# A change to a kernel

A Trainium2 kernel in raw Bass. Each change is traced through the code before it is run; then its result is given, and at the end why.

## The inputs

From the reference program:

~~~python
kernel_name = 'mk_lm_tower_d2_tok_ids512_r4_0f3d0c'
~~~

The reference program's inputs, by name, type and shape:

~~~text
x: int32 [4, 512]
L0_tok_emb_table: float32 [16, 89]
L0_tok_proj_w: float32 [528, 39]
L0_tok_proj_b: float32 [39]
L0_attn_W_q: float32 [8, 128, 64]
L0_attn_W_k: float32 [8, 128, 64]
L0_attn_W_v: float32 [8, 128, 64]
L0_attn_W_o: float32 [8, 64, 128]
L0_ffn_router_w: float32 [128, 4]
L0_ffn_router_b: float32 [4]
L0_ffn_enc_w1: float32 [4, 128, 256]
L0_ffn_enc_b1: float32 [4, 256]
L0_ffn_enc_w2: float32 [4, 256, 256]
L0_ffn_enc_b2: float32 [4, 256]
L0_ffn_enc_g: float32 [4, 256]
L0_ffn_enc_beta: float32 [4, 256]
L0_ffn_attn_in_w: float32 [4, 256, 768]
L0_ffn_attn_in_b: float32 [4, 768]
L0_ffn_attn_out_w: float32 [4, 256, 256]
L0_ffn_attn_out_b: float32 [4, 256]
L0_ffn_lstm_wi_f: float32 [4, 256, 1024]
L0_ffn_lstm_wh_f: float32 [4, 256, 1024]
L0_ffn_lstm_b_f: float32 [4, 1024]
L0_ffn_lstm_wi_b: float32 [4, 256, 1024]
L0_ffn_lstm_wh_b: float32 [4, 256, 1024]
L0_ffn_lstm_b_b: float32 [4, 1024]
L0_ffn_sig_w1: float32 [4, 512, 256]
L0_ffn_sig_b1: float32 [4, 256]
L0_ffn_sig_w2: float32 [4, 256, 256]
L0_ffn_sig_b2: float32 [4, 256]
L0_ffn_tan_w1: float32 [4, 512, 256]
L0_ffn_tan_b1: float32 [4, 256]
L0_ffn_tan_w2: float32 [4, 256, 256]
L0_ffn_tan_b2: float32 [4, 256]
L0_ffn_dec_w1: float32 [4, 256, 256]
L0_ffn_dec_b1: float32 [4, 256]
L0_ffn_dec_w2: float32 [4, 256, 128]
L0_ffn_dec_b2: float32 [4, 128]
L0_ffn_dec_g: float32 [4, 128]
L0_ffn_dec_beta: float32 [4, 128]
L1_attn_A_log: float32 [64]
L1_attn_B_mat: float32 [64, 128]
L1_attn_C_mat: float32 [128, 64]
L1_attn_D_vec: float32 [128]
L1_attn_dt_w: float32 [1, 128]
L1_attn_dt_b: float32 [1]
L1_attn_gamma: float32 [128]
L1_attn_beta: float32 [128]
L1_ffn_W1: float32 [128, 128]
L1_ffn_b1: float32 [128]
L1_ffn_W2: float32 [128, 128]
L1_ffn_b2: float32 [128]
~~~

## The kernel

This version passes the check below. Parts that the changes do not touch are left out, as marked.

~~~python
import concourse.bass as bass
from concourse import mybir
from contextlib import ExitStack
import numpy as np
F32 = mybir.dt.float32
BF16 = mybir.dt.bfloat16
F32R = mybir.dt.float32r
I32 = mybir.dt.int32
ALU = mybir.AluOpType
ACT = mybir.ActivationFunctionType
AX = mybir.AxisListType
P = 128
B, S, D = 4, 512, 128
TOK = B * S
TILES = TOK // P
# ... lines 16 to 24 left out
E, DM, NH, DH = 4, 256, 16, 16
# ... lines 26 to 29 left out
    at, out = 0, {}
# ... lines 31 to 35 left out
ATT, ATT_W = columns(("aow", KH * DM), ("wi", 2 * KH * G4))
POST, POST_W = columns(("sw1", 2 * KH * DM), ("tw1", 2 * KH * DM), ("sw2", KH * DM), ("tw2", KH * DM),
                       ("dw1", KH * DM), ("dw2", KH * D))
COLS = {n: KH * i for i, n in enumerate(("eb1", "eg", "ebeta", "qb", "kb", "aob", "sb1", "tb1", "sb2", "tb2", "db1"))}
BLOCKS = G4 // P
COLS["lb"] = KH * len(COLS)
COLS_W = COLS["lb"] + 2 * BLOCKS
# ... lines 43 to 61 left out
class Core:
    def __init__(self, nc, ctx):
        self.nc, self.ctx = nc, ctx
        self.bank = [ctx.enter_context(nc.psum_tensor(f"bank{i}", [P, 512], F32)) for i in range(8)]
        self.h = self.sb(ctx, "h", [P, TILES, D])
        self.xn = self.sb(ctx, "xn", [P, TILES, D])
        self.xT = self.sb(ctx, "xT", [P, TOK])
        self.ident = self.sb(ctx, "ident", [P, P])
        self.route = self.sb(ctx, "route", [P, TILES, E])
    def sb(self, ctx, name, shape, dt=F32):
        return ctx.enter_context(self.nc.sbuf_tensor(name, shape, dt))
    def sems(self, tag, names):
        made = [self.stage.enter_context(self.nc.semaphore(f"{tag}_{n}")) for n in names.split()]
        self.made += made
        return made
    def run(self, stage, d):
        self.made = []
        with ExitStack() as self.stage:
            stage(self, d)
            clear_signals(self.nc, self.made)
def embed(core, d):
    nc = core.nc
    half = BF // 2 * VOCAB
    with ExitStack() as ctx:
# ... lines 86 to 103 left out
        loaded, zeroed, placed, cast, hot, dft_done, squared, summed, mag_ready, enc_done, enc_ready, h_done, h_kept = \
            core.sems("em", "loaded zeroed placed cast hot dft squared summed mag enc encr h kept")
        with nc.Block() as block:
            @block.sync
            def _(sp):
# ... lines 109 to 114 left out
                sp.dma_start(table[:, 0:D_EMB], d["emb_table"]).then_inc(placed, 16)
                sp.dma_start(bias[:, D_EMB:D], d["proj_b"].unsqueeze(0)).then_inc(placed, 16)
# ... lines 117 to 140 left out
            def _(pe):
# ... lines 142 to 154 left out
                pe.wait_ge(placed, 32)
# ... lines 156 to 174 left out
def layer_norm(core, tag):
    nc = core.nc
    with ExitStack() as ctx:
# ... lines 178 to 184 left out
        with nc.Block() as block:
# ... lines 186 to 201 left out
            def _(act):
                act.wait_ge(var_done, 1)
                nc.scalar.activation(std[:], var[:], ACT.Sqrt).then_inc(std_done, 1)
                for g in range(4):
                    act.wait_ge(turned, g + 1)
                    nc.scalar.activation(core.xT[:, g * 512:(g + 1) * 512], core.bank[g][:], ACT.Copy).then_inc(kept, 1)
# ... lines 208 to 215 left out
def causal_attention(core, d):
# ... lines 217 to 223 left out
    with ExitStack() as ctx:
# ... lines 225 to 254 left out
        with nc.Block() as block:
# ... lines 256 to 265 left out
            def _(pe):
                def project(i):
# ... lines 268 to 270 left out
                    if n < 2 * PAIRS_IN:
                        side, n = divmod(n, PAIRS_IN)
                        nc.tensor.matmul(bank[i % 8][:], w[:, side, n * P:(n + 1) * P], core.xT[:, b * S:(b + 1) * S],
                                         start=True, stop=True).then_inc(projected, 1)
                    else:
                        t = b * BT + n - 2 * PAIRS_IN
                        nc.tensor.matmul(bank[i % 8][:], core.xT[:, t * P:(t + 1) * P], w[:, 2], start=True,
                                         stop=True).then_inc(projected, 1)
                def score(u):
# ... lines 280 to 283 left out
                    lo, hi = qt * P, (qt + 1) * P
                    for head in range(2):
                        rows = slice(head * ADK, (head + 1) * ADK)
                        nc.tensor.matmul(bank[SCORE_BANKS[u % 2][head]][:, 0:hi], qT[rows, n, b * S + lo:b * S + hi],
                                         kT[rows, n, b * S:b * S + hi], start=True, stop=False)
                    for part in range(2):
                        for head in range(2):
                            rows = slice(head * ADK, (head + 1) * ADK)
                            last = nc.tensor.matmul(bank[SCORE_BANKS[u % 2][head]][:, lo:hi], fold16[rows, part, 0],
                                                    fold16[rows, part, 1], start=False, stop=part == 1)
                    last.then_inc(scored, 1)
                def turn(pair, piece):
# ... lines 296 to 306 left out
                    for head in range(2):
                        for kt in range(BT):
# ... lines 309 to 311 left out
                            for qt in range(kt, BT):
                                lo = at + (qt - kt) * P
                                last = nc.tensor.transpose(bank[TURN_BANKS[piece]][:, lo:lo + P],
# ... lines 315 to 341 left out
                for step in range(ALL + 1):
# ... lines 343 to 345 left out
                    if step > 0:
                        turn(step - 1, A0)
                        turn(step - 1, B0)
                        turn(step - 1, A13)
# ... lines 350 to 352 left out
                    if step > 0:
                        turn(step - 1, B13)
                        turn(step - 1, AB2)
# ... lines 356 to 366 left out
            def _(dve):
# ... lines 368 to 415 left out
                for b in range(B):
                    dve.wait_ge(o_mm, b + 1)
                    hb = core.h[:, b * BT:(b + 1) * BT]
                    nc.vector.tensor_tensor(hb, bank[b][:].rearrange("p (t d) -> p t d", d=D), hb, ALU.add
                                            ).then_inc(o_kept, 1)
            @block.scalar
            def _(act):
                def keep_projection(i):
                    act.wait_ge(projected, i + 1)
                    scale = float(ADK) ** -0.5 if projection(i)[1] < PAIRS_IN else 1.0
                    nc.scalar.activation(projected_to(i), bank[i % 8][:], ACT.Copy, scale=scale).then_inc(kept_a, 1)
# ... lines 427 to 436 left out
                def keep_turned(pair, piece):
# ... lines 438 to 440 left out
                    nc.scalar.activation(pT[:, pair % 2, piece], bank[TURN_BANKS[piece]][:], ACT.Copy
                                         ).then_inc(turn_kept_a, 1)
                def keep_values(pair):
                    b, n = divmod(pair, PAIRS_IN)
                    act.wait_ge(valued, pair + 1)
                    nc.scalar.activation(qT[:, n, b * S:(b + 1) * S], bank[6][:], ACT.Copy).then_inc(out_kept, 1)
# ... lines 447 to 464 left out
def router(core, d):
    nc = core.nc
    with ExitStack() as ctx:
# ... lines 468 to 476 left out
        with nc.Block() as block:
# ... lines 478 to 482 left out
            def _(pe):
                pe.wait_ge(loaded, 32)
                for t in range(TILES):
                    last = nc.tensor.matmul(core.bank[0][:, t * E:(t + 1) * E], core.xT[:, t * P:(t + 1) * P], rw[:],
# ... lines 487 to 510 left out
def experts_encode(core, d):
    nc, bank = core.nc, core.bank
    with ExitStack() as ctx:
# ... lines 514 to 539 left out
        def weight(s, name, part, lo, n):
            width = {"ew1": DM, "ew2": DM, "qkv": 3 * DM}[name]
            at = ENC[name] + part * width + lo
# ... lines 543 to 549 left out
        with nc.Block() as block:
            @block.sync
            def _(sp):
                def load_expert(e):
                    half = e % 2
                    for lo, hi, signal in ((0, ENC["ew2"], ew1_in), (ENC["ew2"], ENC["qkv"], ew2_in),
                                           (ENC["qkv"], ENC_W, qkv_in)):
                        sp.dma_start(w[:, half, lo:hi], d["w_encode"][e, :, lo:hi]).then_inc(signal[half], 16)
                        if lo == 0:
                            sp.dma_start(cols[:, half], d["cols"][e]).then_inc(vectors_in[half], 16)
                            for n, name in enumerate(("eb2", "vb")):
# ... lines 561 to 589 left out
            def _(pe):
                def encode1(b):
# ... lines 592 to 595 left out
                    for m in range(KH):
                        nc.tensor.matmul(bank[m][:], weight(b, "ew1", 0, m * P, P), core.xT[:, b % B * S:(b % B + 1) * S],
# ... lines 598 to 719 left out
            def _(act):
# ... lines 721 to 730 left out
                def first_part(b, side):
# ... lines 732 to 734 left out
                    nc.scalar.activation(parts[:, b % 2, side, 0], qk[:, side], ACT.Copy).then_inc(part1[side], 1)
                def second_parts(b):
                    for side in (1, 0):
                        act.wait_ge(rested[side], b + 1)
                        nc.scalar.activation(parts[:, b % 2, side, 1], rest[:, side], ACT.Copy
# ... lines 740 to 767 left out
ZX_STEPS = 16
SLABS = E * B
PARTS = 3
PIECES, PIECE = 2 * (E // 2) * KH, 2 * G4
SHARE = 512
SHARES = PIECES * PIECE // SHARE
# ... lines 774 to 783 stand in the diff
    RING_END = RING * BT * S * 2
    with ExitStack() as ctx:
        w = core.sb(ctx, "bw", [P, ATT_W - KH * G4])
        wi = (core.zx_first[:, 0].rearrange("p g n t -> p (g n t)"), w[:, ATT["wi"]:])
        cols = core.sb(ctx, "bcols", [P, COLS_W])
# ... lines 789 to 798 left out
        on = core.xn[:, 0:BT * NH * DH // D].rearrange("p t d -> p (t d)").rearrange(
            "p (t h r) -> p t h r", t=BT, h=NH)
        oT = core.xT[:, 0:KH * S].rearrange("p (k n) -> p k n", k=KH)
        aT = core.xT[:, KH * S:2 * KH * S].rearrange("p (k n) -> p k n", k=KH)
        zs = (core.zs_first, core.zx_second[:].rearrange("p w g n t -> p (w g) n t"))
# ... lines 804 to 838 left out
        with nc.Block() as block:
            @block.sync
            def _(sp):
                def load_heads(slab, half):
                    heads = slice(half * NH // 2, (half + 1) * NH // 2)
                    for side, dst in ((0, qp), (1, kp)):
                        for n, pair in enumerate(PAIRS):
# ... lines 846 to 852 left out
                def load_in_weights(e, way):
                    lo, hi = (ATT["wi"] + (way + n) * KH * G4 for n in range(2))
                    sp.dma_start(wi[way], d["w_attend"][e, :, lo:hi]).then_inc(wi_in[way], 16)
                def load_columns(e):
                    sp.dma_start(cols[:], d["cols"][e]).then_inc(cols_in, 16)
                def store_products(slab, way):
                    sp.wait_ge(z_kept, NH * slab + BLOCKS * (way + 1))
# ... lines 860 to 874 left out
                def load_parts(lo, hi):
                    sp.dma_start(core.parts[:, lo:hi], d["wh_parts"][:, lo:hi]).then_inc(parts_in, 16)
                def load_first_products(way):
                    chunk = (0, S // ZX_STEPS - 1)[way]
                    at = chunk * ZX_STEPS * BLOCKS
                    sp.wait_ge(z_stored[way], 16 * (SLABS - 1))
                    for e in range(E):
                        blocks = min(B, SLABS - 1 - e * B)
                        sp.dma_start(core.zx_first[:, way, e * B:e * B + blocks].rearrange("p g n t -> p g (n t)"),
                                     d["zx"][way, e, 0:blocks, :, at:at + ZX_STEPS * BLOCKS].rearrange("b p n -> p b n")
                                     ).then_inc(zx_first_in, 16)
                def copy_first_products(way):
                    chunk = (0, S // ZX_STEPS - 1)[way]
                    sp.wait_ge(z_kept, NH * (SLABS - 1) + BLOCKS * (way + 1))
# ... lines 889 to 897 left out
                for slab in range(SLABS + 1):
# ... lines 899 to 922 left out
                    if 0 < slab < SLABS:
# ... lines 924 to 927 left out
                        if slab % B == 0 and slab < SLABS:
                            sp.wait_ge(z_mm, NH * (slab - 1) + BLOCKS)
# ... lines 930 to 934 left out
                sp.wait_ge(z_mm, NH * (SLABS - 1) + BLOCKS)
# ... lines 936 to 943 left out
            def _(pe):
# ... lines 945 to 1012 left out
                def product(slab, n, k):
                    way, block = divmod(n, BLOCKS)
# ... lines 1015 to 1028 left out
                for j in range(LAST_STEP):
                    slab, at = turned_in(j)
                    made, first, end = products_of(j)
# ... lines 1032 to 1045 left out
                    elif end > first:
                        for k in range(KH):
                            product(made, first, k)
# ... lines 1049 to 1066 left out
                    elif end > first + 1:
                        for k in range(KH):
                            product(made, end - 1, k)
# ... lines 1070 to 1079 left out
            def _(dve):
# ... lines 1081 to 1096 left out
                def keep_product(slab, n):
                    way, block = divmod(n, BLOCKS)
# ... lines 1099 to 1103 left out
                    nc.vector.tensor_scalar(zs[way][:, :, block],
                                            product_bank(slab, n)[:].rearrange("p (c t) -> p c t", t=ZX_STEPS),
# ... lines 1106 to 1109 left out
                for j in range(LAST_STEP + 1):
                    slab, at = turned_in(j)
                    earlier, first_before, end_before = products_of(j - 1)
                    made, first, end = products_of(j)
# ... lines 1114 to 1122 left out
                    if end > first:
                        keep_product(made, first)
# ... lines 1125 to 1136 left out
            def _(pool):
                def split(j):
# ... lines 1139 to 1170 left out
                for j in range(HEADS):
                    split(j)
# ... lines 1173 to 1177 left out
            def _(act):
                def keep_rows(j):
                    act.wait_ge(rows_mm, j + 1)
                    nc.scalar.activation(qp[KROWS:KROWS + 3, j % NH], bank[5][KROWS:KROWS + 3, :], ACT.Copy
# ... lines 1182 to 1188 left out
                def keep_values(g):
# ... lines 1190 to 1192 left out
                    nc.scalar.activation(o[:, g % 4], bank[6][:], ACT.Copy).then_inc(o_kept, 1)
                def keep_divided(slab, k):
# ... lines 1195 to 1197 left out
                    nc.scalar.activation(oT[:, k], turn_bank(slab, k)[:], ACT.Copy).then_inc(oT_kept, 1)
# ... lines 1199 to 1230 left out
CHAINS = ((0, 0), (1, 0), (0, 1), (1, 1))
# ... lines 1232 to 1236 left out
HS_STEPS = 32
TURN = 2 * HS_STEPS
def recurrence(core, d):
    nc, bank = core.nc, core.bank
    chains = len(CHAINS)
    pairs = E // 2
    with ExitStack() as ctx:
        parts = core.parts[:].rearrange("p (w g k n e q c) -> p w g k n e q c", w=2, g=pairs, k=KH, n=PARTS, e=2, q=QUARTERS)
        zx = (core.zx_first, core.zx_second)
        hs = core.sb(ctx, "lhs", [P, 2, 2, KH, E * B, HS_STEPS])
        tz = core.sb(ctx, "ltz", [P, chains, BLOCKS * SLOT])
        half = core.sb(ctx, "lhalf", [P, chains, 2, BLOCKS, ROWS_OF_8])
# ... lines 1249 to 1266 left out
            return core.sems("ls", " ".join(f"{name}{x}" for x in range(chains)))
        (made, turned, paired, summed, gated, multiplied, celled, tanhed, stated, rest1, ready, placed) = (
            four(n) for n in ("made", "turned", "paired", "summed", "gated", "multiplied", "celled", "tanhed", "stated", "rest1",
                              "ready", "placed"))
        zx_in = [core.sems("ls", "zxin00 zxin01"), core.sems("ls", "zxin10 zxin11")]
# ... lines 1272 to 1286 stand in the diff
                with pe.Fori(0, S // PE_STEPS) as turn:
                    for i in range(PE_STEPS):
                        for x, (way, g) in enumerate(CHAINS):
                            pe.wait_ge(ready[x], PE_STEPS * turn + i + 1)
# ... lines 1291 to 1299 left out
                            last.then_inc(made[x], 1)
            @block.vector
            def _(dve):
                def turn_products(x, t):
                    dve.wait_ge(made[x], t + 1)
                    nc.vector.transpose(tz[:, x].rearrange("p (n w) -> p n w", w=SLOT)[:, :, 0:32],
                                        bank[x][:, 0:256].rearrange("p (n c) -> p n c", n=BLOCKS)).then_inc(turned[x], 1)
                def sum_pairs(x, t):
                    dve.wait_ge(placed[x], t + 1)
                    dve.wait_ge(turned[x], t + 1)
                    rows = tz[:, x].rearrange("p (n m r) -> p m n r", n=BLOCKS, r=ROWS_OF_8)
# ... lines 1311 to 1365 left out
            def _(pool):
# ... lines 1367 to 1382 left out
                for way in range(2):
                    for buf in range(2):
                        pool.sem_inc(hs_out[way][buf], 1)
                def keep_state(x, i):
                    way, g = CHAINS[x]
                    at = i % HS_STEPS if way == 0 else HS_STEPS - 1 - i % HS_STEPS
                    out = hs[:, way, i // HS_STEPS % 2, :, 8 * g:8 * g + 8, at]
                    return nc.gpsimd.tensor_tensor(out.rearrange("p k (e b) -> p k e b", e=2), units(gate[:, x, 2]),
                                                   units(tc[:, x]), ALU.mult)
                def place_input(x, i):
                    way, g = CHAINS[x]
                    at = i % ZX_STEPS if way == 0 else ZX_STEPS - 1 - i % ZX_STEPS
                    rows = tz[:, x].rearrange("p (n w) -> p n w", n=BLOCKS)[:, :, 32:32 + ROWS_OF_8]
                    nc.gpsimd.tensor_copy(rows, zx[i // ZX_STEPS % 2][:, way, 8 * g:8 * g + 8, :, at].rearrange(
                        "p r n -> p n r")).then_inc(placed[x], 1)
                for t in range(S):
                    for x, (way, g) in enumerate(CHAINS):
                        if t % ZX_STEPS == 0 and g == 0 and t > 0:
                            chunk = t // ZX_STEPS
                            pool.wait_ge(zx_in[way][chunk % 2], 16 * ((chunk + 1) // 2))
                        if t % HS_STEPS == 1 and g == 0:
                            pool.wait_ge(hs_out[way][t // HS_STEPS % 2], 16 * (t // TURN) + 1)
                        pool.wait_ge(tanhed[x], t + 1)
                        keep_state(x, (t - 1) % TURN)
                        place_input(x, t)
# ... lines 1408 to 1413 stand in the diff
                    for x, (w, g) in enumerate(CHAINS):
                        if w == way:
                            sp.wait_ge(placed[x], steps)
                def store_and_load(turn, more):
                    for c in range(TURN // ZX_STEPS):
                        for way in range(2):
# ... lines 1420 to 1437 stand in the diff
    nc, bank = core.nc, core.bank
    STEPS = E * B
    Y_BANK = 2
    HALVES = B // 2
    IN, OWN, OUT = range(3)
    HIGH, LOW = range(2)
    PRODUCTS = ((HIGH, HIGH), (HIGH, LOW), (LOW, HIGH))
    SPLIT_W = POST["dw2"]
    SPLIT = 512
    BESIDE = 2
    TURN_BANKS = {IN: (4, 5, 3, 4), OUT: (7, 6, 0, 1)}
# ... lines 1449 to 1460 stand in the diff
        gt = core.sb(ctx, "cgt", [P, 4, S])
        g = core.sb(ctx, "cg", [P, KH, S])
        g_parts = core.sb(ctx, "cgparts", [P, 2, KH, S], F32R)
        d1 = core.sb(ctx, "cd1", [P, KH, S])
# ... lines 1465 to 1487 left out
        sg = core.sb(ctx, "ssg", [P, TILES, D])
        hbeta = core.sb(ctx, "shbeta", [P, TILES, D])
        h2 = core.sb(ctx, "sh2", [P, TILES, D])
        mw = core.sb(ctx, "fw", [P, 2, P])
        wm = core.sb(ctx, "fwm", [P, 2, P])
# ... lines 1493 to 1499 stand in the diff
        norm_std = core.sb(ctx, "nstd", [P, 3, TILES])
        norm_rstd = core.sb(ctx, "nrstd", [P, 3, TILES])
        shift = core.sb(ctx, "nshift", [P, TILES])
        (tail_in, masked, wide_ready, a_exp, a_ready, dtu_mm, sig_done, dt_done, da_done, dbu_done, scanned, beta_added,
         y2_mm, normed_beside, centred, h2_done, hb_done, mixed1, acted, mixed2, finished, stored) = core.sems(
            "tl", "in masked wide aexp aready dtumm sig dt da dbu scanned betaadded ymm beside centred h2 hb mix1 acted mix2 "
# ... lines 1506 to 1509 left out
        (hid_mm, hid_kept, gate_mm, gate_kept, product, d1_mm, d1_kept, y_mm,
# ... lines 1511 to 1514 left out
        (mem_in, mem_high, mem_low, sw_high, sw_low, tw_high, tw_low, rest_high, rest_low, hid_high, hid_low, g_high,
         g_low) = core.sems("ea", "memin memhigh memlow swhigh swlow twhigh twlow resthigh restlow hidhigh hidlow ghigh "
                                  "glow")
        sw_in, tw_in, rest_in = core.sems("ea", "sw tw rest")
        dw2_in, vectors_in = (core.sems("ea", f"{n}0 {n}1") for n in ("dw2", "vec"))
        def weight(name, part, k, m):
            at = POST[name] + k * DM + m * P
# ... lines 1522 to 1527 left out
        with nc.Block() as block:
            @block.sync
            def _(sp):
                def load_tail():
                    for dst, src in ((bT, d["B_T"]), (dtw, d["dt_w"]), (alog, d["A_log"]), (cT, d["C_T"]),
                                     (dtb, d["dt_b"].partition_broadcast(P)), (diag, d["D_diag"]),
                                     (gamma, d["gamma"].partition_broadcast(P)), (beta, d["beta"].partition_broadcast(P)),
                                     (mw, d["mix_w"]), (keep, d["tril_T"]), (b1, d["mix_b1"]),
# ... lines 1536 to 1549 stand in the diff
                    sp.dma_start(rows[:, e % 2], d["rows"][e, ROWS["db2"]:ROWS_W].partition_broadcast(P)
                                 ).then_inc(vectors_in[e % 2], 16)
                    sp.dma_start(dw2[:, e % 2], d["w_after"][e, :, SPLIT_W:POST_W]).then_inc(dw2_in[e % 2], 16)
                def load_first_weights(e):
                    load_weights(e, 0, POST["tw1"], sw_in, sw_low, 2)
# ... lines 1555 to 1565 stand in the diff
                load_tail()
                for s in range(2, STEPS):
                    load_states(s)
                    if s % B == 1 and 1 < s // B + 1 < E:
                        e = s // B + 1
                        sp.wait_ge(y_mm, B * (e - 1))
                        sp.wait_ge(summed, BT * B * (e - 1))
                        load_first_weights(e)
                        load_later_weights(e)
                        load_vectors(e)
                for b in range(B):
                    sp.wait_ge(finished, b + 1)
                    sp.dma_start(d["out"].rearrange("(t p) d -> p t d", p=P)[:, b * BT:(b + 1) * BT],
                                 result[:, b * BT:(b + 1) * BT]).then_inc(stored, 16)
# ... lines 1580 to 1592 stand in the diff
                    high, low = (parts[:, part, at:at + SPLIT] for part in (HIGH, LOW))
                    nc.gpsimd.tensor_copy(high, w[:, at:at + SPLIT]).then_inc(high_done, 1)
# ... lines 1595 to 1608 stand in the diff
                def split_decoder_weights(e):
                    if e > 0:
                        pool.wait_ge(d1_mm, KH * B * e)
                    split_columns(POST["dw1"], rest_high, rest_low, 3 * e + 3)
# ... lines 1613 to 1619 stand in the diff
                        split_hidden_weights(s // B)
                        split_gate_weights(s // B)
                pool.wait_ge(tail_in, TAIL_LOADS * 16)
                nc.gpsimd.tensor_copy(dtw_wide[:], dtw[:, 0:1].broadcast_to([P, NST])).then_inc(wide_ready, 1)
                nc.gpsimd.tensor_tensor(wm[:], mw[:], keep[:].unsqueeze(1).broadcast_to([P, 2, P]), ALU.mult
                                        ).then_inc(masked, 1)
                for b in range(B):
                    of = slice(b * BT, (b + 1) * BT)
                    pool.wait_ge(summed, BT * (STEPS - B + b + 1))
                    nc.gpsimd.tensor_tensor(hbeta[:, of], core.h[:, of], beta[:].unsqueeze(1).broadcast_to([P, BT, D]),
                                            ALU.add).then_inc(beta_added, 1)
                for b in range(B):
                    of = slice(b * BT, (b + 1) * BT)
                    pool.wait_ge(h2_done, BT * (b + 1))
                    nc.gpsimd.tensor_tensor(hb[:, of], h2[:, of], b2[:].unsqueeze(1).broadcast_to([P, BT, D]),
                                            ALU.add).then_inc(hb_done, 1)
            @block.tensor
            def _(pe):
                def hidden(s):
                    for m in range(4):
# ... lines 1640 to 1643 left out
                        for k in range(4):
                            if m == 0:
                                pe.wait_ge(mem_low, 4 * s + k + 1)
                            for of_w, of_x in PRODUCTS:
                                last = nc.tensor.matmul(
                                    bank[4 + m][:], weight(("sw1", "tw1")[m // 2], of_w, k, m % 2),
                                    mem_parts[:, s % 2, of_x, k], start=k == 0 and (of_w, of_x) == PRODUCTS[0],
                                    stop=k == 3 and (of_w, of_x) == PRODUCTS[-1])
                        last.then_inc(hid_mm, 1)
# ... lines 1653 to 1682 left out
                def decode2(s):
                    pe.wait_ge(gate_kept, min(4 * (s + 1) + 1, 4 * STEPS))
# ... lines 1685 to 1687 left out
                    for t in range(BT):
                        for k in range(KH):
                            last = nc.tensor.matmul(bank[Y_BANK][:, t * D:(t + 1) * D], d1[:, k, t * P:(t + 1) * P],
                                                    dw2[:, s // B % 2, k * D:(k + 1) * D], start=k == 0,
                                                    stop=k == KH - 1)
                    last.then_inc(y_mm, 1)
                for s in range(STEPS):
# ... lines 1695 to 1700 left out
                def turn(norm, b):
# ... lines 1702 to 1707 left out
                    if norm == IN:
                        if b < 2:
                            pe.wait_ge(hid_kept, 4 * STEPS)
                        elif b == 2:
                            pe.wait_ge(gate_kept, 4 * STEPS)
# ... lines 1713 to 1726 left out
                def steps_and_inputs(b):
                    half = slice(b % 2 * NST, (b % 2 + 1) * NST)
                    x = core.xT[:, b * S:(b + 1) * S]
                    pe.wait_ge(n_kept[IN], b + 1)
                    if b == 0:
                        pe.wait_ge(hid_kept, 4 * STEPS)
                        pe.wait_ge(wide_ready, 1)
                        pe.wait_ge(tail_in, TAIL_LOADS * 16)
                    elif b == 2:
                        pe.wait_ge(d1_kept, KH * STEPS)
                    nc.tensor.matmul(bank[DT_BANKS[b // 2]][half, :], dtw_wide[:], x, start=True, stop=True)
                    nc.tensor.matmul(bank[U_BANKS[b // 2]][half, :], bT[:], x, start=True, stop=True).then_inc(dtu_mm, 1)
                def feed_through(b):
                    if b == 0:
                        pe.wait_ge(n_kept[IN], 2)
                    elif b == 1:
                        pe.wait_ge(y_kept, STEPS)
                    else:
                        pe.wait_ge(n_kept[IN], b + 1)
                    for t in range(BT):
                        at = b * S + t * P
                        nc.tensor.matmul(bank[STATE_BANKS[b]][:, t * D:(t + 1) * D], core.xT[:, at:at + P], diag[:],
# ... lines 1749 to 1756 left out
                def mix1(b):
# ... lines 1758 to 1760 left out
                    nc.tensor.matmul(bank[STATE_BANKS[b]][:], wm[:, 0], core.xT[:, b * S:(b + 1) * S], start=True,
                                     stop=True).then_inc(mixed1, 1)
                def mix2(b):
                    pe.wait_ge(acted, b + 1)
                    for t in range(BT):
                        last = nc.tensor.matmul(bank[TURN_BANKS[OUT][b]][:, t * D:(t + 1) * D],
                                                act_out[:, b, t * P:(t + 1) * P], wm[:, 1], start=True, stop=True)
                    last.then_inc(mixed2, 1)
                decode1(STEPS - 1)
                turn(IN, 0)
                pe.wait_ge(y_kept, STEPS - 1)
                decode2(STEPS - 1)
                turn(IN, 1)
                steps_and_inputs(0)
                turn(IN, 2)
# ... lines 1776 to 1779 left out
                turn(IN, 3)
# ... lines 1781 to 1786 left out
                for half in range(2):
                    for b in (2 * half, 2 * half + 1):
                        turn(OUT, b)
# ... lines 1790 to 1793 left out
            def _(act):
# ... lines 1795 to 1805 left out
                def keep_turned(norm, b):
                    act.wait_ge(n_turned[norm], b + 1)
                    nc.scalar.activation(core.xT[:, b * S:(b + 1) * S], bank[TURN_BANKS[norm][b]][:], ACT.Copy
# ... lines 1809 to 1818 left out
                    act.wait_ge(n_shift[OUT], b + 1 if b < BESIDE else b)
                    for t in range(b * BT, (b + 1) * BT):
                        nc.scalar.activation(core.xn[:, t], h2[:, t], ACT.Identity, scale=norm_rstd[:, OUT, t:t + 1],
                                             bias=shift[:, t:t + 1]).then_inc(n_normed[OUT], 1)
                def bend(b):
# ... lines 1824 to 1836 stand in the diff
                        nc.scalar.activation(hid_parts[:, HIGH, m], bank[4 + m][:], ACT.Relu, bias=bias
                                             ).then_inc(hid_high, 1)
# ... lines 1839 to 1844 stand in the diff
                        act.wait_ge(gate_mm, 4 * s + m + 1)
                        nc.scalar.activation(gt[:, m], bank[(m + 2) % 4][:], (ACT.Sigmoid, ACT.Tanh)[m // 2],
                                             bias=col(s, ("sb2", "tb2")[m // 2], m % 2)).then_inc(gate_kept, 1)
                    if s == 2:
# ... lines 1849 to 1852 left out
                    if s >= STEPS - 2:
                        root_of(IN, s - STEPS + 2)
                decode1(STEPS - 1)
                keep_turned(IN, 0)
                root_of(IN, 2)
                root(STEPS - 1)
# ... lines 1859 to 1886 left out
            def _(dve):
# ... lines 1888 to 1928 left out
                def measure(norm, b):
# ... lines 1930 to 1933 left out
                    else:
                        dve.wait_ge(summed, BT * (STEPS - B + b + 1))
# ... lines 1936 to 1969 left out
                def centre(b):
                    for t in range(BT):
                        nc.vector.scalar_tensor_tensor(
                            out=sg[:, b * BT + t], in0=bank[STATE_BANKS[b]][:, t * D:(t + 1) * D],
                            scalar=norm_mv[:, OWN, b * BT + t, 0:1], in1=gamma[:], op0=ALU.subtract, op1=ALU.mult
                            ).then_inc(centred, 1)
                def add_to_h(b):
# ... lines 1977 to 1979 left out
                    for t in range(b * BT, (b + 1) * BT):
                        nc.vector.scalar_tensor_tensor(out=h2[:, t], in0=sg[:, t], scalar=norm_rstd[:, OWN, t:t + 1],
                                                       in1=hbeta[:, t], op0=ALU.mult, op1=ALU.add).then_inc(h2_done, 1)
# ... lines 1983 to 1988 left out
                def finish(b):
                    of = slice(b * BT, (b + 1) * BT)
                    dve.wait_ge(mixed2, b + 1)
                    dve.wait_ge(hb_done, b + 1)
# ... lines 1993 to 2001 stand in the diff
                        nc.vector.tensor_copy(high, w[:, at:at + SPLIT]).then_inc(sw_high, 1)
                        dve.wait_ge(sw_high, 2 * e + n + 1)
                        nc.vector.tensor_tensor(low, w[:, at:at + SPLIT], high, ALU.subtract).then_inc(sw_low, 1)
                def rest_of_hidden(s, m):
                    dve.wait_ge(hid_high, 4 * s + m + 1)
                    dve.wait_ge(hid_kept, 4 * s + m + 1)
                    nc.vector.tensor_tensor(hid_parts[:, LOW, m], hid[:, m], hid_parts[:, HIGH, m], ALU.subtract
                                            ).then_inc(hid_low, 1)
                def gate(s, m):
# ... lines 2011 to 2013 left out
                    nc.vector.tensor_copy(g_parts[:, HIGH, m], g[:, m]).then_inc(g_high, 1)
                    dve.wait_ge(g_high, KH * s + m + 1)
                    nc.vector.tensor_tensor(g_parts[:, LOW, m], g[:, m], g_parts[:, HIGH, m], ALU.subtract
                                            ).then_inc(g_low, 1)
                split_first_weights(0)
                for k in range(4):
                    dve.wait_ge(mem_high, k + 1)
                    nc.vector.tensor_tensor(mem_parts[:, 0, LOW, k], memT[:, k], mem_parts[:, 0, HIGH, k], ALU.subtract
                                            ).then_inc(mem_low, 1)
# ... lines 2023 to 2025 left out
                for s in range(STEPS):
                    for m in range(4):
                        rest_of_hidden(s, m)
                    if s % B == B - 1 and s < STEPS - 1:
# ... lines 2030 to 2039 left out
                    if s > STEPS - B:
                        measure(IN, s - STEPS + B - 1)
                    if s >= STEPS - 2:
                        normalise(s - STEPS + 2)
                keep_decoded(STEPS - 1)
                normalise(2)
                norm_and_sum(STEPS - 1)
# ... lines 2047 to 2073 left out
def pack(x, **w):
# ... lines 2075 to 2118 left out
    out["w_after"] = n.concatenate([rows(spread(ff[c])) for c in ("sig_w1", "tan_w1")]
                                   + [rows(ff[c]) for c in ("sig_w2", "tan_w2", "dec_w1", "dec_w2")], 2)
    inb = ff["attn_in_b"]
    out["cols"] = n.concatenate(
        [cols(a) for a in (ff["enc_b1"], ff["enc_g"], ff["enc_beta"], inb[:, 0:DM], inb[:, DM:2 * DM],
                           ff["attn_out_b"], ff["sig_b1"], ff["tan_b1"], ff["sig_b2"], ff["tan_b2"], ff["dec_b1"])]
        + [n.moveaxis(permute_gates(ff["lstm_b_" + c]).reshape(E, BLOCKS, P), 1, 2) for c in "fb"], 2)
# ... lines 2126 to 2128 left out
    wh = wh.reshape(2, E // 2, 2, KH, P, BLOCKS, 4, 32)
# ... lines 2130 to 2143 left out
def build(nc, d):
    with ExitStack() as ctx:
        core = Core(nc, ctx)
        d["zx"] = nc.dram_tensor("zx", (2, E, B, P, S * BLOCKS), F32, kind="Internal").ap()
# ... lines 2148 to 2150 left out
        d["hs"] = nc.dram_tensor("hs", (2, KH, E, B, P, S), F32, kind="Internal").ap()
# ... lines 2152 to 2176 left out
~~~

## The check

Each version is built for the chip and then run in the instruction-level simulator with its race detector on. The run must end, and the outputs must be finite and agree with the reference within bounds. A version can fail by a data race, a semaphore race, a deadlock, NaN or inf, wrong values, a read of memory that it has not written, or a refusal by the build. The simulator fills memory that was never written with NaN and refuses most reads of bytes that still belong to an earlier tile.

## Change 1, to the kernel above

~~~diff
--- before.py
+++ after.py
@@ -774,10 +774,10 @@
 SHARES_IN = 3
 def experts_attend(core, d):
     nc, bank = core.nc, core.bank
+    core.zs_first = core.sb(core.ctx, "lzsfirst", [P, S // ZX_STEPS, BLOCKS, ZX_STEPS])
     core.lstm = core.ctx.enter_context(ExitStack())
     core.parts = core.sb(core.lstm, "lparts", [P, PIECES * PARTS * PIECE], BF16)
     core.zx_first = core.sb(core.lstm, "lzxfirst", [P, 2, SLABS, BLOCKS, ZX_STEPS])
-    core.zs_first = core.sb(core.lstm, "lzsfirst", [P, S // ZX_STEPS, BLOCKS, ZX_STEPS])
     core.zx_second = core.sb(core.lstm, "lzxsecond", [P, 2, SLABS, BLOCKS, ZX_STEPS])
     core.z_last = core.lstm.enter_context(nc.semaphore("ls_zlast"))
     parts_in, zx_first_in = core.sems("ba", "partsin zxfirst")
@@ -1272,15 +1272,25 @@
         hs_out = [core.sems("ls", "hsout00 hsout01"), core.sems("ls", "hsout10 hsout11")]
         (zeroed,) = core.sems("ls", "zeroed")
         core.made.append(core.z_last)
+        core.w_first, core.mem_first, core.mem_last, core.hs_last = (
+            core.ctx.enter_context(nc.semaphore(f"ls_{n}")) for n in ("wfirst", "memfirst", "memlast", "hslast"))
+        mem = core.xT[:].rearrange("p (k s) -> p k s", k=4)
+        LAST_CHUNK = S // HS_STEPS - 1
         def load_zx(sp, way, c, buf):
             first = c * ZX_STEPS if way == 0 else c * -ZX_STEPS + (S - ZX_STEPS)
             sp.dma_start(zx[buf][:, way].rearrange("p g n t -> p g (n t)"),
                          d["zx"][way].rearrange("e b p n -> p (e b) n")[:, :, bass.ds(first * BLOCKS, ZX_STEPS * BLOCKS)]
                          ).then_inc(zx_in[way][buf], 16)
-        def store_hs(sp, way, c, buf):
+        def store_hs(sp, way, c, buf, signal):
             first = c * HS_STEPS if way == 0 else c * -HS_STEPS + (S - HS_STEPS)
             sp.dma_start(d["hs"][way].rearrange("k e b p t -> p (k e b) t")[:, :, bass.ds(first, HS_STEPS)],
-                         hs[:, way, buf].rearrange("p k g t -> p (k g) t")).then_inc(hs_out[way][buf], 16)
+                         hs[:, way, buf].rearrange("p k g t -> p (k g) t")).then_inc(signal, 16)
+        def load_first_states(sp, way):
+            lo = (0, HS_STEPS)[way]
+            sp.wait_ge(hs_out[way][0], 16 * (S // TURN) + 1)
+            sp.dma_start(mem[:, 2 * way:2 * way + 2, lo:lo + S - HS_STEPS],
+                         d["hs"][way, :, 0, 0, :, lo:lo + S - HS_STEPS].rearrange("k p t -> p k t")
+                         ).then_inc(core.mem_first, 16)
         with nc.Block() as block:
             @block.tensor
             def _(pe):
@@ -1408,6 +1418,12 @@
                 for x in range(chains):
                     pool.wait_ge(tanhed[x], S + 1)
                     keep_state(x, TURN - 1).then_inc(placed[x], 1)
+                for x, (way, g) in enumerate(CHAINS):
+                    if g == 0:
+                        at = (S - HS_STEPS, 0)[way]
+                        pool.wait_ge(placed[x], S + 1)
+                        nc.gpsimd.tensor_copy(mem[:, 2 * way:2 * way + 2, at:at + HS_STEPS],
+                                              hs[:, way, LAST_CHUNK % 2, :, 0]).then_inc(core.mem_last, 1)
             @block.sync
             def _(sp):
                 def both(way, steps):
@@ -1420,18 +1436,24 @@
                             if more or c < 2:
                                 both(way, TURN * turn + ZX_STEPS * (c + 1))
                                 load_zx(sp, way, TURN // ZX_STEPS * turn + (c + 2), c % 2)
+                            if not more and c == 2:
+                                load_first_states(sp, way)
                             if c % 2 == 1:
                                 both(way, TURN * turn + ZX_STEPS * (c + 1) + 1)
-                                store_hs(sp, way, 2 * turn + c // 2, c // 2)
+                                store_hs(sp, way, 2 * turn + c // 2, c // 2,
+                                         hs_out[way][c // 2] if more or c == 1 else core.hs_last)
                 sp.wait_ge(core.z_last, 2 * 16)
                 for way in range(2):
                     load_zx(sp, way, 1, 1)
+                sp.dma_start(core.zs_first[:].rearrange("p c n t -> p (c n t)")[:, 0:POST["dw2"]],
+                             d["w_after"][0, :, 0:POST["dw2"]]).then_inc(core.w_first, 16)
                 with sp.Fori(0, S // TURN - 1) as turn:
                     store_and_load(turn, True)
                 store_and_load(S // TURN - 1, False)
                 for way in range(2):
-                    for buf in range(2):
-                        sp.wait_ge(hs_out[way][buf], 16 * (S // TURN) + 1)
+                    sp.wait_ge(hs_out[way][1], 16 * (S // TURN - 1) + 1)
+                sp.wait_ge(core.mem_first, 2 * 16)
+                sp.wait_ge(core.w_first, 16)
     core.lstm.close()
 TAIL_LOADS = 12
 def experts_after(core, d):
@@ -1449,12 +1471,12 @@
     DT_BANKS, U_BANKS = (6, 0), (7, 1)
     STATE_BANKS = (5, 2, 3, 4)
     with ExitStack() as ctx:
-        w = core.sb(ctx, "cw", [P, SPLIT_W])
+        w = core.zs_first[:].rearrange("p c n t -> p (c n t)")
         parts = core.sb(ctx, "cwparts", [P, 2, SPLIT_W], F32R)
         dw2 = core.sb(ctx, "cdw2", [P, 2, POST_W - SPLIT_W])
         cols = core.sb(ctx, "ccols", [P, 2, COLS_W])
         rows = core.sb(ctx, "crows", [P, 2, 3 * D])
-        memT = core.sb(ctx, "cmemT", [P, 4, S])
+        memT = core.xT[:].rearrange("p (k s) -> p k s", k=4)
         mem_parts = core.sb(ctx, "cmemparts", [P, 2, 2, 4, S], F32R)
         hid = core.sb(ctx, "chid", [P, 4, S])
         hid_parts = core.sb(ctx, "chidparts", [P, 2, 4, S], F32R)
@@ -1493,7 +1515,9 @@
         keep = core.sb(ctx, "fkeep", [P, P])
         b1 = core.sb(ctx, "fb1", [P, 1])
         b2 = core.sb(ctx, "fb2", [P, D])
-        act_out, hb, result = memT, hbeta, sg
+        act_out = core.sb(ctx, "fact", [P, B, S])
+        hb, result = hbeta, sg
+        core.made += [core.w_first, core.mem_first, core.mem_last, core.hs_last]
         norm_stats = core.sb(ctx, "nstats", [P, 3, TILES, 6])
         norm_mv = core.sb(ctx, "nmv", [P, 3, TILES, 2])
         norm_var = core.sb(ctx, "nvar", [P, 3, TILES])
@@ -1536,14 +1560,12 @@
                                      (b2, d["mix_b2"].partition_broadcast(P))):
                         sp.dma_start(dst[:], src).then_inc(tail_in, 16)
                 def load_states(s):
-                    if s > 0:
-                        sp.wait_ge(mem_low, 4 * s)
+                    sp.wait_ge(mem_low, 4 * s)
                     for way in range(2):
                         sp.dma_start(memT[:, 2 * way:2 * way + 2],
                                      d["hs"][way, :, s // B, s % B].rearrange("k p t -> p k t")).then_inc(mem_in, 16)
                 def load_weights(e, lo, hi, signal, split, per_expert):
-                    if e > 0:
-                        sp.wait_ge(split, per_expert * e)
+                    sp.wait_ge(split, per_expert * e)
                     sp.dma_start(w[:, lo:hi], d["w_after"][e, :, lo:hi]).then_inc(signal, 16)
                 def load_vectors(e):
                     sp.dma_start(cols[:, e % 2], d["cols"][e]).then_inc(vectors_in[e % 2], 16)
@@ -1555,11 +1577,9 @@
                 def load_later_weights(e):
                     load_weights(e, POST["tw1"], POST["sw2"], tw_in, tw_low, 2)
                     load_weights(e, POST["sw2"], SPLIT_W, rest_in, rest_low, 3)
-                load_first_weights(0)
-                load_states(0)
-                load_later_weights(0)
                 load_vectors(0)
                 load_vectors(1)
+                sp.wait_ge(core.hs_last, 2 * 16)
                 load_states(1)
                 load_first_weights(1)
                 load_later_weights(1)
@@ -1580,13 +1600,9 @@
                 sp.wait_ge(stored, 16 * B)
             @block.gpsimd
             def _(pool):
-                def split_states(s):
-                    pool.wait_ge(mem_in, 32 * (s + 1))
-                    if s >= 2:
-                        pool.wait_ge(hid_mm, 4 * (s - 1))
+                def rest_of_states(s):
                     for k in range(4):
                         high, low = (mem_parts[:, s % 2, part, k] for part in (HIGH, LOW))
-                        nc.gpsimd.tensor_copy(high, memT[:, k]).then_inc(mem_high, 1)
                         pool.wait_ge(mem_high, 4 * s + k + 1)
                         nc.gpsimd.tensor_tensor(low, memT[:, k], high, ALU.subtract).then_inc(mem_low, 1)
                 def split_columns(at, high_done, low_done, n):
@@ -1595,14 +1611,16 @@
                     pool.wait_ge(high_done, n)
                     nc.gpsimd.tensor_tensor(low, w[:, at:at + SPLIT], high, ALU.subtract).then_inc(low_done, 1)
                 def split_hidden_weights(e):
-                    pool.wait_ge(tw_in, 16 * (e + 1))
                     if e > 0:
+                        pool.wait_ge(tw_in, 16 * e)
                         pool.wait_ge(hid_mm, 4 * B * e)
+                    else:
+                        pool.wait_ge(core.w_first, 16)
                     for n in range(2):
                         split_columns(POST["tw1"] + n * SPLIT, tw_high, tw_low, 2 * e + n + 1)
                 def split_gate_weights(e):
-                    pool.wait_ge(rest_in, 16 * (e + 1))
                     if e > 0:
+                        pool.wait_ge(rest_in, 16 * e)
                         pool.wait_ge(gate_mm, 4 * B * e)
                     for n in range(2):
                         split_columns(POST[("sw2", "tw2")[n]], rest_high, rest_low, 3 * e + n + 1)
@@ -1613,7 +1631,7 @@
                 split_hidden_weights(0)
                 split_gate_weights(0)
                 for s in range(1, STEPS):
-                    split_states(s)
+                    rest_of_states(s)
                     if s % B == 1:
                         split_decoder_weights(s // B)
                     elif s % B == 0:
@@ -1824,13 +1842,15 @@
                     act.wait_ge(mixed1, b + 1)
                     nc.scalar.activation(act_out[:, b], bank[STATE_BANKS[b]][:], ACT.Gelu, bias=b1[:, 0:1]
                                          ).then_inc(acted, 1)
+                def high_of_states(s, k):
+                    nc.scalar.activation(mem_parts[:, s % 2, HIGH, k], memT[:, k], ACT.Copy).then_inc(mem_high, 1)
+                act.wait_ge(core.mem_first, 2 * 16)
+                act.wait_ge(core.mem_last, 2)
+                for k in range(4):
+                    high_of_states(0, k)
                 for s in range(STEPS):
                     if s % B == 0:
                         act.wait_ge(vectors_in[s // B % 2], 32 * (s // B // 2 + 1))
-                    if s == 0:
-                        for k in range(4):
-                            act.wait_ge(mem_in, 32)
-                            nc.scalar.activation(mem_parts[:, 0, HIGH, k], memT[:, k], ACT.Copy).then_inc(mem_high, 1)
                     for m in range(4):
                         bias = col(s, ("sb1", "tb1")[m // 2], m % 2)
                         act.wait_ge(hid_mm, 4 * s + m + 1)
@@ -1839,6 +1859,9 @@
                         if s > 0:
                             act.wait_ge(hid_low, 4 * (s - 1) + m + 1)
                         nc.scalar.activation(hid[:, m], bank[4 + m][:], ACT.Relu, bias=bias).then_inc(hid_kept, 1)
+                        if s < STEPS - 1:
+                            act.wait_ge(mem_in, 32 * (s + 1))
+                            high_of_states(s + 1, m)
                     if s > 0:
                         decode1(s - 1)
                     for m in range(4):
@@ -1993,9 +2016,11 @@
                     nc.vector.tensor_tensor(result[:, of], bank[TURN_BANKS[OUT][b]][:].rearrange("p (t n) -> p t n", t=BT),
                                             hb[:, of], ALU.add).then_inc(finished, 1)
                 def split_first_weights(e):
-                    dve.wait_ge(sw_in, 16 * (e + 1))
                     if e > 0:
+                        dve.wait_ge(sw_in, 16 * e)
                         dve.wait_ge(hid_mm, 4 * B * e - 2)
+                    else:
+                        dve.wait_ge(core.w_first, 16)
                     for n in range(2):
                         at = POST["sw1"] + n * SPLIT
                         high, low = (parts[:, part, at:at + SPLIT] for part in (HIGH, LOW))
~~~

### Trace

1. Hunks, in order.
   - `zs_first` moves from `core.lstm` to `core.ctx`, so it outlives the recurrence.
   - `recurrence` gains semaphores `w_first`, `mem_first`, `mem_last`, `hs_last` on `core.ctx`, a view `mem` of `core.xT`, a `signal` argument to `store_hs`, and `load_first_states`.
   - Pool gains two tail copies from `hs` into `mem`.
   - SP calls `load_first_states` at c == 2 of the last turn, signals the last stores on `hs_last`, loads expert 0's weights into `zs_first`, and changes its end waits.
   - `experts_after`: `w` is `zs_first`, `memT` is `core.xT`, `act_out` gets its own buffer, and the four semaphores join `core.made`.
   - SP drops the expert 0 and state 0 loads and waits `hs_last`. Pool loses the high split; ACT gains it. The counts of `sw_in`, `tw_in`, `rest_in` and `mem_in` shift by one load.

2. Shapes. `zs_first` is 32 x 8 x 16 = 4096 floats (BLOCKS = 8 from `wi`: 16·8·16 = 2048 = KH·G4). `POST["dw2"]` = 1024 + 1024 + 512·3 = 3584, so every slice of `w` fits. `mem` is [P, 4, 512], the same as the old `memT`. In `experts_after`, 14336 + 8192 bytes go and 16384 + 8192 come: 2 KiB of growth. Unprinted allocations prevent a total.

3. Is `zs_first` free when the weights arrive? `sp.wait_ge(core.z_last, 2 * 16)` stands before the DMA. Its increments sit in left-out lines; the same wait already guards the overwrite of `zx_second`, the other way's staging buffer. Readers wait `core.w_first` at 16 (DVE and pool), and SP waits it before the block ends.

4. Counts of `hs_out`. Pool gives each 1. With S = 512 and TURN = 64 there are 8 turns, the last being 7. Buffer 0 stores chunks 0, 2, ..., 14: 1 + 8·16 = 129, which is `16 * (S // TURN) + 1`. Buffer 1 stores chunks 1, ..., 13 on `hs_out`: 1 + 7·16 = 113; chunk 15 goes to `hs_last`. The end wait on `[1]` is 113. The totals agree, so nothing is left pending at the clear.

5. What does `load_first_states` read? For way 0 it reads columns 0:480 of slab 0, chunks 0 to 14. For way 1 it reads columns 32:512, and chunk c sits at 480 - 32c, again chunks 0 to 14. It therefore reads both the even chunks (buffer 0) and the odd ones (buffer 1), in DRAM.
   - Its only own wait is `sp.wait_ge(hs_out[way][0], 16 * (S // TURN) + 1)`, the even chunks.
   - Chunk 13 is stored on turn 6, c = 3, and signals `hs_out[way][1]` from 97 to 113.

6. Does another wait bring chunk 13's completion to SP first? In turn 7, SP's last wait before c = 2 is `both(way, TURN * turn + ZX_STEPS * (c + 1) + 1)` with c = 1, so placed >= 481, reached when pool has placed t = 480.
   - Pool's waits on `hs_out[way][1]` fall at t = 417 (16·6 + 1 = 97, chunk 11) and at t = 481 (113, chunk 13).
   - The t = 481 wait comes after the placing that SP saw. At t = 449 pool waits on buffer 0.
   - At c == 2 with `more` false, the `both` before `load_zx` is skipped. SP's own wait of 113 on buffer 1 stands after the loops, behind the read.
   - So no semaphore path orders the write of chunk 13 before the read of columns 416:448 (way 0) or 64:96 (way 1).

7. Could queue order cover it? Both are DMAs from SP. The Trainium skill's DMA page says a DMA that reads what an earlier one wrote must wait for that earlier DMA's completion semaphore, and that sharing a queue or engine is no substitute. It also says a semaphore increment is strongly ordered after earlier writes of its SDMA engine. Chunks 13 and 14 have the same 128-partition shape and probably use the same 16 engines, so silicon would likely return the right data. That is an effect across two semaphores; a detector following the waits need not credit it. Chunk 13 was issued 32 steps earlier, so stale values are unlikely; the exposure is an unordered DRAM pair.

8. Pool's tail copies: `pool.wait_ge(placed[x], S + 1)` counts 512 placings plus the final state. Chunk 15 is in buffer 1, and slab 0 gives [P, 2, 32]. Columns 480:512 and 0:32 are disjoint from the DMA's. `mem_last` reaches 2, for the two g == 0 chains, and ACT waits 2.

9. Can the still-reading chunk 15 store meet new tiles? `hs` sits after about 40.75 KiB + 128 KiB if allocation is a stack. The early writes of `experts_after` to `parts`, `mem_parts`, `hid`, `hid_parts` and the vectors end below about 130 KiB. `d1` and the tail come after ACT's `act.wait_ge(mem_in, 32 * (s + 1))`, and SP's `hs_last` wait precedes that load. Unprinted early memsets cannot be judged.

10. ACT's high split: at loop s it overwrites the half of state s - 1 after hid_mm >= 4s + 1, which replaces pool's removed `hid_mm` wait of 4s. Pool's low split waits `mem_high`, so it inherits the order. `load_states(s)` waits mem_low >= 4s: for s = 1, DVE's four subtractions of state 0; for s = 15, 60. First mem_in wait: 32, from `load_states(1)`.

11. Deadlock? ACT loop 5 needs state 6, which SP loads after y_mm >= 4, summed >= 16 and rest_low >= 6. Pool reaches rest_low 6 after `rest_of_states(5)`, fed by ACT loop 4, and d1_mm >= 8, state 3's decode. `decode2(3)` needs gate_kept 17, given in loop 4. Where `root` runs is left out, but `root(STEPS - 1)` in the tail fits loop 4 for state 3. No cycle appears.

12. `keep_turned(IN, 0)` overwrites `xT`. By then ACT has seen hid_mm 64, and `hidden(15)` waited mem_low 64, so every read of `memT` is over.

13. Weighing: the counts, shapes and later waits hold. The one uncovered access is `load_first_states` reading chunk 13 with no wait on `hs_out[way][1]`, met at the end of the recurrence on every schedule as an unordered DRAM write and read. A data race is forecast; the doubt is whether the detector credits same-queue DMA completion order.

Verdict before the run: it fails with a data race (chance of passing: 37 in 100).

### Result

The version passed the check. It also gave the right result on a Trainium2 chip.

## Why change 1 passed

A near version failed with a semaphore race:

~~~text
SemaphoreRace: SP (I-76997) waits for semaphore $127 ls_memfirst >= 32, which can be met by SP (I-76985) (incremented it to 16), SP (I-76987) (incremented it to 32) and also by SP (I-76985) (incremented it to 16), SP (I-76987) (incremented it to 32), Pool (I-76802) (incremented it to 33), Pool (I-76804) (incremented it to 34): on hardware the wait may pass after either.
~~~

From that version to this one:

~~~diff
--- before.py
+++ after.py
@@ -1273,6 +1273,6 @@
         (zeroed,) = core.sems("ls", "zeroed")
         core.made.append(core.z_last)
-        core.w_first, core.mem_first, core.hs_last = (
-            core.ctx.enter_context(nc.semaphore(f"ls_{n}")) for n in ("wfirst", "memfirst", "hslast"))
+        core.w_first, core.mem_first, core.mem_last, core.hs_last = (
+            core.ctx.enter_context(nc.semaphore(f"ls_{n}")) for n in ("wfirst", "memfirst", "memlast", "hslast"))
         mem = core.xT[:].rearrange("p (k s) -> p k s", k=4)
         LAST_CHUNK = S // HS_STEPS - 1
@@ -1424,5 +1424,5 @@
                         pool.wait_ge(placed[x], S + 1)
                         nc.gpsimd.tensor_copy(mem[:, 2 * way:2 * way + 2, at:at + HS_STEPS],
-                                              hs[:, way, LAST_CHUNK % 2, :, 0]).then_inc(core.mem_first, 1)
+                                              hs[:, way, LAST_CHUNK % 2, :, 0]).then_inc(core.mem_last, 1)
             @block.sync
             def _(sp):
@@ -1518,5 +1518,5 @@
         act_out = core.sb(ctx, "fact", [P, B, S])
         hb, result = hbeta, sg
-        core.made += [core.w_first, core.mem_first, core.hs_last]
+        core.made += [core.w_first, core.mem_first, core.mem_last, core.hs_last]
         norm_stats = core.sb(ctx, "nstats", [P, 3, TILES, 6])
         norm_mv = core.sb(ctx, "nmv", [P, 3, TILES, 2])
@@ -1845,5 +1845,6 @@
                 def high_of_states(s, k):
                     nc.scalar.activation(mem_parts[:, s % 2, HIGH, k], memT[:, k], ACT.Copy).then_inc(mem_high, 1)
-                act.wait_ge(core.mem_first, 2 * 16 + 2)
+                act.wait_ge(core.mem_first, 2 * 16)
+                act.wait_ge(core.mem_last, 2)
                 for k in range(4):
                     high_of_states(0, k)
~~~

The easiest place to break is `load_first_states`, which reads chunks 0 to 14 back from DRAM behind one wait: `sp.wait_ge(hs_out[way][0], 16 * (S // TURN) + 1)`. That is 129, so chunk 14 has posted all 16 increments. Chunk 13, on `hs_out[way][1]`, is covered indirectly. Both stores leave SP with 128 partitions as their slowest dimension, so by the Trainium skill's DMA page each uses all 16 engines. An engine's semaphore write lands only after its earlier writes, across queues. This is the likely reason the checker is content; no message confirms it.

The near version shows the other risk. Pool's two copies into `mem` incremented `core.mem_first`, as did the two DMAs. SP's wait for 32 could then be met by DMA increments to 32, or with Pool's increments to 33 and 34 mixed in: "on hardware the wait may pass after either". The rule behind the message, for a wait like this one that counts only DMA increments: an increment that the wait does not count must be ordered after the wait, or after the increments that the wait counts; Pool's were ordered after neither.

Here Pool signals `core.mem_last`, so `sp.wait_ge(core.mem_first, 2 * 16)` equals the total of two DMAs. ACT takes both, `act.wait_ge(core.mem_first, 2 * 16)` and `act.wait_ge(core.mem_last, 2)`, before its first `high_of_states(0, k)`.

The trace in hindsight. Steps 6 and 7 went wrong, and step 13 built on them. Step 6 rightly found no wait on `hs_out[way][1]` for chunk 13 before the read, but concluded "no semaphore path orders the write". Step 7 then cited the strongly ordered increment and dismissed it: "a detector following the waits need not credit it". That was assumed, not checked.

`store_hs` gives chunks 13 and 14 identical shapes on the same queue, so 16 engines each was countable, not merely probable. The 129 requires chunk 14's whole increment. The warning about two DMAs on one queue concerns a reader with no sufficient completion wait; here SP waits for a later store whose increments follow the earlier writes on every engine.

Step 8 counted `mem_last`, but no step totalled the increments of `core.mem_first` against SP's wait for 32, which is the near version's fault. Two loads of 16 would have closed it.

To carry over. When one DMA's completion wait must also cover an earlier store, check that it requires the full increment and that both are on the same queue and use the same engines. When a new producer joins a handoff, total every increment against every wait on that semaphore.
